# A change to a kernel

A Trainium2 kernel in Tile for eight cores. Each change is traced through the code before it is run; then its result is given, and at the end why.

## The inputs

From the reference program:

~~~python
kernel_name = 'mk_perceiver_d1_seqx_r4_1ae3d5'
~~~

The reference program's inputs, by name, type and shape, before any split over the cores:

~~~text
x: bfloat16 [2, 64, 256]
ctx_1024: bfloat16 [2, 1024, 256]
L0_xattn_Wq: bfloat16 [256, 1024]
L0_xattn_Wkv: bfloat16 [256, 2048]
L0_xattn_null_key: bfloat16 [64]
L0_xattn_null_value: bfloat16 [64]
L0_xattn_Wout: bfloat16 [1024, 256]
L0_xattn_bout: bfloat16 [256]
L0_attn_Wq: bfloat16 [256, 256]
L0_attn_Wk: bfloat16 [256, 256]
L0_attn_Wv: bfloat16 [256, 512]
L0_attn_Wg: bfloat16 [256, 512]
L0_attn_Wgk1: bfloat16 [256, 16]
L0_attn_Wgk2: bfloat16 [16, 256]
L0_attn_bgk2: bfloat16 [256]
L0_attn_Wo: bfloat16 [512, 256]
L0_attn_g_norm_weight: bfloat16 [128]
L0_ffn_wg: bfloat16 [256, 8]
L0_ffn_fc1_w: bfloat16 [8, 1024, 256]
L0_ffn_fc1_b: bfloat16 [8, 1024]
L0_ffn_fc2_w: bfloat16 [8, 1024, 256]
L0_ffn_fc2_b: bfloat16 [8, 256]
L0_ffn_ln_gamma: bfloat16 [256]
L0_ffn_ln_beta: bfloat16 [256]
~~~

## The kernel

This version passes the check below.

~~~python
import math
import ml_dtypes
import numpy as np
from concourse import bass, mybir
BF = mybir.dt.bfloat16
F32 = mybir.dt.float32
ACT = mybir.ActivationFunctionType
ALU = mybir.AluOpType
AX = mybir.AxisListType
STAGE = 0
HEAD4 = ("core_a", "core_b")
ALL8 = ("core_a", "core_b", "hbm")
def input_shard_spec():
    return {
        "ctx_1024": ("hbm", None, None),
        "L0_xattn_Wq": (None, HEAD4),
        "L0_attn_Wq": (None, HEAD4),
        "L0_attn_Wk": (None, HEAD4),
        "L0_attn_Wv": (None, HEAD4),
        "L0_attn_Wg": (None, HEAD4),
        "L0_attn_Wgk2": (None, HEAD4),
        "L0_attn_bgk2": (HEAD4,),
        "L0_ffn_fc1_w": (ALL8, None, None),
        "L0_ffn_fc1_b": (ALL8, None),
        "L0_ffn_fc2_w": (ALL8, None, None),
        "L0_ffn_fc2_b": (ALL8, None),
    }
def _constants():
    eye = np.eye(128)
    cols = {}
    parts = []
    pos = 0
    def add(name, a):
        nonlocal pos
        full = np.zeros((128, a.shape[1]))
        full[: a.shape[0]] = a
        cols[name] = (pos, pos + a.shape[1])
        parts.append(full)
        pos += a.shape[1]
    add("ident", eye)
    half = np.arange(128) // 64
    add("block", (half[:, None] == half[None, :]).astype(float))
    add("eye2", np.concatenate([np.eye(64), np.eye(64)], 0))
    t = np.arange(128)
    add("tri", (t[:, None] < t[None, :]).astype(float))
    t = np.arange(64)
    spans, masks = [], []
    for hs in (32, 16, 8, 4, 2, 1):
        mid = t // (2 * hs) * (2 * hs) + hs
        u, tt, mm = t[:, None], t[None, :], mid[None, :]
        left = (tt < mm) & (u > tt) & (u < mm)
        right = (tt >= mm) & (u >= mm) & (u <= tt)
        spans.append((left | right).astype(float))
        same = (t[:, None] // (2 * hs)) == (t[None, :] // (2 * hs))
        masks.append((same & (t[:, None] < mid[:, None]) & (t[None, :] >= mid[None, :])) * 0.125)
    add("spans", np.concatenate(spans, 1))
    diag = np.eye(64) * 0.0625
    add("masks", np.concatenate([np.concatenate(masks[:3] + [diag], 1), np.concatenate(masks[3:] + [diag], 1)], 0))
    add("iota8", np.tile(np.arange(8.0), (128, 1)))
    return np.concatenate(parts, 1).astype(ml_dtypes.bfloat16), cols
def kernel(tc, ins, outs):
    engines = {mybir.EngineType.PE, mybir.EngineType.Activation, mybir.EngineType.DVE}
    with tc.manual_schedule(engines=engines):
        _kernel(tc, {k: v[:] for k, v in ins.items()}, outs[0][:])
def _kernel(tc, ins, out):
    nc = tc.nc
    groups = [list(range(8))]
    PE, V, S, P, SP = nc.tensor, nc.vector, nc.scalar, nc.gpsimd, nc.sync
    const_np, ccols = _constants()
    const_d = nc.inline_tensor(const_np, name="consts")
    NCONST = const_np.shape[1]
    with tc.sbuf_pool(name="sb", bufs=1) as sb:
        def T(name, shape, dt=BF):
            return sb.tile(shape, dt, name=name)
        ctx = T("ctx", [128, 8, 256])
        x = T("x", [128, 256])
        idt = T("idt", [128, 128])
        cs1 = T("cs1", [128, 192])
        cst = T("cst", [128, NCONST - 320])
        wq = T("wq", [128, 2, 256])
        wk = T("wk", [128, 2, 256])
        wv = T("wv", [128, 2, 256])
        wout = T("wout", [128, 8, 256])
        nv = T("nv", [128, 128])
        nk = T("nk", [128, 1])
        aq = T("aq", [128, 2, 64])
        ak = T("ak", [128, 2, 64])
        av = T("av", [128, 2, 128])
        ag = T("ag", [128, 2, 128])
        gk1 = T("gk1", [128, 2, 16])
        gk2 = T("gk2", [16, 64])
        wo = T("wo", [128, 4, 256])
        gnw = T("gnw", [128, 1])
        f1 = T("f1", [128, 8, 256])
        f2 = T("f2", [128, 8, 256])
        wg = T("wg", [128, 2, 8])
        bout = T("bout", [1, 256])
        bgk = T("bgk", [1, 64])
        b1 = T("b1", [1, 1024])
        b2 = T("b2", [1, 256])
        gamma = T("gamma", [128, 256])
        beta = T("beta", [128, 256])
        pid_sp = nc.sync.partition_id()
        pid_v = nc.vector.partition_id()
        ctx_v = ins["ctx_1024"].rearrange("b (p c) d -> (b p) c d", p=128)
        chunk2 = lambda w: w.rearrange("(c p) n -> p c n", p=128)
        row = lambda a: a.rearrange("(o d) -> o d", o=1)
        col = lambda a: a.rearrange("(d o) -> d o", o=1)
        wkv = chunk2(ins["L0_xattn_Wkv"])
        off = (pid_sp // 2) * 256
        SP.dma_start(out=x[:], in_=ins["x"].rearrange("b t d -> (b t) d"))
        SP.dma_start(out=idt[:], in_=const_d[:, 0:128])
        SP.dma_start(out=ctx[:, 0:4], in_=ctx_v[:, 0:4])
        SP.dma_start(out=ctx[:, 4:8], in_=ctx_v[:, 4:8])
        SP.dma_start(out=wk[:], in_=wkv[:, :, bass.ds(off, 256)])
        SP.dma_start(out=wq[:], in_=chunk2(ins["L0_xattn_Wq"]))
        SP.dma_start(out=wv[:], in_=wkv[:, :, bass.ds(off + 1024, 256)])
        SP.dma_start(out=cs1[:], in_=const_d[:, 128:320])
        P.dma_start(out=nk[0:64], in_=col(ins["L0_xattn_null_key"]))
        P.dma_start(out=nk[64:128], in_=col(ins["L0_xattn_null_key"]))
        for j in range(2):
            P.dma_start(out=nv[:, 64 * j : 64 * j + 64], in_=row(ins["L0_xattn_null_value"]).to_broadcast((128, 64)))
        P.dma_start(out=gk1[:], in_=chunk2(ins["L0_attn_Wgk1"]))
        P.dma_start(out=gk2[:], in_=ins["L0_attn_Wgk2"])
        P.dma_start(out=bout[:], in_=row(ins["L0_xattn_bout"]))
        P.dma_start(out=bgk[:], in_=row(ins["L0_attn_bgk2"]))
        SP.dma_start(out=f1[:], in_=ins["L0_ffn_fc1_w"].rearrange("e (p c) d -> (e p) c d", p=128))
        SP.dma_start(out=wout[:], in_=chunk2(ins["L0_xattn_Wout"]))
        SP.dma_start(out=cst[:], in_=const_d[:, 320:])
        SP.dma_start(out=wg[:], in_=chunk2(ins["L0_ffn_wg"]))
        SP.dma_start(out=ak[:], in_=chunk2(ins["L0_attn_Wk"]))
        SP.dma_start(out=aq[:], in_=chunk2(ins["L0_attn_Wq"]))
        SP.dma_start(out=ag[:], in_=chunk2(ins["L0_attn_Wg"]))
        SP.dma_start(out=av[:], in_=chunk2(ins["L0_attn_Wv"]))
        SP.dma_start(out=gnw[:], in_=col(ins["L0_attn_g_norm_weight"]))
        SP.dma_start(out=wo[:], in_=chunk2(ins["L0_attn_Wo"]))
        SP.dma_start(out=b1[:], in_=ins["L0_ffn_fc1_b"])
        SP.dma_start(out=b2[:], in_=ins["L0_ffn_fc2_b"])
        SP.dma_start(out=f2[:], in_=ins["L0_ffn_fc2_w"].rearrange("e (p c) d -> (e p) c d", p=128))
        SP.dma_start(out=gamma[:], in_=row(ins["L0_ffn_ln_gamma"]).to_broadcast((128, 256)))
        SP.dma_start(out=beta[:], in_=row(ins["L0_ffn_ln_beta"]).to_broadcast((128, 256)))
        C = lambda n: cst[:, ccols[n][0] - 320 : ccols[n][1] - 320]
        ident = idt[:]
        tri = C("tri")
        block, eye2 = cs1[:, 0:128], cs1[:, 128:192]
        spans = C("spans")[0:64]
        masks = C("masks").rearrange("p (i t) -> p i t", i=4)
        iota8 = C("iota8")
        S.preload_act_table_set("abs_reciprocal_sqrt_and_small")
        warm = T("warm", [128, 512])
        V.memset(warm[:], 0.0)
        ones_t, nones_t, mean_t = T("ones_t", [128, 128]), T("nones_t", [128, 128]), T("mean_t", [128, 128])
        eps5 = T("eps5", [128, 1], F32)
        V.memset(eps5[:], 1e-5)
        V.memset(ones_t[:], 1.0)
        V.memset(nones_t[:], -1.0)
        V.memset(mean_t[:], 1.0 / 128)
        ones, nones, mean, ones1 = ones_t[:], nones_t[:], mean_t[:], ones_t[0:1]
        qbd = T("qbd", [128, 2, 128])
        V.memset(qbd[:], 0.0)
        def stats(src, name):
            st = T(name + "_st", [128, 6], F32)
            mv = T(name + "_mv", [128, 2], F32)
            V.bn_stats(out=st[:], in_=src)
            V.bn_aggr(out=mv[:], in_=st[:])
            return mv
        def act_rstd(mv, name):
            rs = T(name + "_rs", [128, 1], F32)
            S.activation(rs[:], mv[:, 1:2], ACT.Abs_reciprocal_sqrt, bias=eps5[:])
            return rs
        mine1 = [T(f"mine1{p}", [128, 64]) for p in range(2)]
        every1 = [T(f"every1{p}", [128, 8, 64]) for p in range(2)]
        mine2 = T("mine2", [128, 64])
        every2 = T("every2", [128, 8, 64])
        mine3 = [T(f"mine3{j}", [128, 128]) for j in range(2)]
        every3 = [T(f"every3{j}", [128, 8, 128]) for j in range(2)]
        with tc.psum_pool(name="p1", bufs=1) as p1:
            w1 = lambda name, shape, dt=F32: p1.tile(shape, dt, name=name, tag="w", bufs=3)
            s1 = lambda name, shape, dt=F32: p1.tile(shape, dt, name=name, tag="s", bufs=4)
            wu_cur = [p1.tile([128, 512], F32, name="wu")]
            def fill(n, cols=512):
                for i in range(n):
                    PE.matmul(wu_cur[0][:, 0:cols], warm[:, 0:128], warm[:, 0:cols], start=True, stop=True)
            fill(4)
            fill(1, 256)
            mv0 = stats(x[:], "ln0")
            rs0 = act_rstd(mv0, "ln0")
            S.preload_act_table_set("exp_and_others")
            nkt = T("nkt", [128, 1])
            S.activation(nkt[:], nk[:], ACT.Tanh)
            blockf = T("blockf", [128, 128], F32)
            P.tensor_copy(blockf[:], block)
            ctxT = T("ctxT", [128, 2, 8, 128])
            kT = T("kT", [128, 2, 1024])
            def ctx_tr(h):
                for d in range(2):
                    t_ps = s1("ctxT_ps", [128, 4, 128], BF)
                    for c in range(4):
                        PE.transpose(t_ps[:, c, :], ctx[:, 4 * h + c, 128 * d : 128 * d + 128], ident)
                    V.tensor_copy(ctxT[:, d, 4 * h : 4 * h + 4], t_ps[:])
            def k_proj(p, h):
                k_ps = w1("k_ps", [128, 512])
                for d in range(2):
                    PE.matmul(k_ps[:], wk[:, d, 128 * p : 128 * p + 128], ctxT[:, d, 4 * h : 4 * h + 4, :], start=d == 0, stop=d == 1)
                S.activation(kT[:, p, 512 * h : 512 * h + 512], k_ps[:], ACT.Tanh)
            selb = T("selb", [128, 64])
            V.tensor_copy(selb[:], idt[:, bass.ds((pid_v % 2) * 64, 64)])
            selr0 = T("selr0", [128, 64])
            selm0 = T("selm0", [128, 64])
            V.tensor_scalar(out=selr0[:], in0=selb[:], scalar1=rs0[:], scalar2=None, op0=ALU.mult)
            V.tensor_scalar(out=selm0[:], in0=selb[:], scalar1=mv0[:, 0:1], scalar2=rs0[:], op0=ALU.mult, op1=ALU.mult)
            ctx_tr(0)
            q_ps = w1("q_ps", [128, 512])
            for d in range(2):
                PE.matmul(q_ps[:, 64 * d : 64 * d + 64], x[:, 128 * d : 128 * d + 128], selr0[:], start=True, stop=False)
                PE.matmul(q_ps[:, 64 * d : 64 * d + 64], nones, selm0[:], start=False, stop=True)
            xnT0 = T("xnT0", [128, 2, 64])
            V.tensor_copy(xnT0[:].rearrange("p a t -> p (a t)"), q_ps[:, 0:128])
            ctx_tr(1)
            for p in range(2):
                for d in range(2):
                    PE.matmul(q_ps[:, 128 + 64 * p : 192 + 64 * p], wq[:, d, 128 * p : 128 * p + 128], xnT0[:, d, :], start=d == 0, stop=d == 1)
            for j in range(2):
                sl = slice(64 * j, 64 * j + 64)
                S.activation(qbd[sl, :, sl], q_ps[sl, 128:256].rearrange("p (a q) -> p a q", a=2), ACT.Tanh)
            k_proj(0, 0)
            k_proj(0, 1)
            k_proj(1, 0)
            mx = T("mx", [128, 2, 2], F32)
            nm = T("nm", [128, 2], F32)
            nb = T("nb", [128, 2], F32)
            ncol = T("ncol", [128, 2], F32)
            pexp = T("pexp", [128, 2, 8, 128])
            PT = T("PT", [128, 2, 8, 128])
            v_sb = T("v_sb", [128, 8, 128])
            cT = T("cT", [128, 2, 128])
            acc = T("acc", [128, 2, 2], F32)
            pn = T("pn", [128, 2], F32)
            rd = T("rd", [128, 2], F32)
            dg = T("dg", [128, 2, 64], F32)
            dgn = T("dgn", [128, 2, 128])
            rdr = T("rdr", [128, 2, 64], F32)
            s_ps = {}
            def score(p, h):
                t_ = s_ps[p, h] = s1("s_ps", [128, 512])
                PE.matmul(t_[:], qbd[:, p, :], kT[:, p, 512 * h : 512 * h + 512], start=True, stop=True)
                V.tensor_reduce(out=mx[:, p, h : h + 1], in_=t_[:], axis=AX.X, op=ALU.max)
            def row_max(p):
                V.tensor_scalar(out=nm[:, p : p + 1], in0=mx[:, p, 0:1], scalar1=mx[:, p, 1:2], scalar2=ncol[:, p : p + 1], op0=ALU.max, op1=ALU.max)
                V.tensor_scalar(out=nb[:, p : p + 1], in0=nm[:, p : p + 1], scalar1=-0.125, scalar2=None, op0=ALU.mult)
            def exp_half(p, h):
                S.activation(pexp[:, p, 4 * h : 4 * h + 4].rearrange("p c j -> p (c j)"), s_ps[p, h][:], ACT.Exp, scale=0.125, bias=nb[:, p : p + 1], accum_out=acc[:, p, h : h + 1])
            def v_proj(i):
                t_ = w1("v_ps", [128, 4, 128])
                for k in range(4):
                    for d in range(2):
                        PE.matmul(t_[:, k, :], ctxT[:, d, 4 * i + k, :], wv[:, d, 128:256], start=d == 0, stop=d == 1)
                S.copy(v_sb[:, 4 * i : 4 * i + 4], t_[:])
            def c_half(h, c_ps):
                for d in range(2):
                    for c in range(4 * h, 4 * h + 4):
                        PE.matmul(c_ps[:, d, :], ctx[:, c, 128 * d : 128 * d + 128], PT[:, 0, c, :], start=c + d == 0, stop=c == 7, skip_group_check=True)
            def p_tr(p, h):
                t_ = w1("pT_ps", [128, 4, 128], BF)
                for c in range(4):
                    PE.transpose(t_[:, c, :], pexp[:, p, 4 * h + c, :], ident)
                return t_
            def p_cp(p, h, t_):
                V.tensor_copy(PT[:, p, 4 * h : 4 * h + 4], t_[:])
            def p_tr_split(p, h):
                for k in range(2):
                    t_ = w1("pT_ps", [128, 2, 128], BF)
                    for c in range(2):
                        PE.transpose(t_[:, c, :], pexp[:, p, 4 * h + 2 * k + c, :], ident)
                    dst = PT[:, p, 4 * h + 2 * k : 4 * h + 2 * k + 2]
                    (S.copy if k else V.tensor_copy)(dst, t_[:])
            def null_exp(p):
                S.activation(pn[:, p : p + 1], ncol[:, p : p + 1], ACT.Exp, scale=0.125, bias=nb[:, p : p + 1])
                P.tensor_scalar(out=dgn[:, p], in0=ident, scalar1=pn[:, p : p + 1], scalar2=None, op0=ALU.mult)
            def den_sum(p):
                V.tensor_scalar(out=rd[:, p : p + 1], in0=acc[:, p, 0:1], scalar1=acc[:, p, 1:2], scalar2=pn[:, p : p + 1], op0=ALU.add, op1=ALU.add)
            def den_rec(p):
                V.reciprocal(rd[:, p : p + 1], rd[:, p : p + 1])
            def den_diag(p):
                V.tensor_scalar(out=dg[:, p], in0=eye2, scalar1=rd[:, p : p + 1], scalar2=None, op0=ALU.mult)
            def o_null(p, o_ps):
                PE.matmul(o_ps[:], nv[:], dgn[:, p], start=False, stop=True, skip_group_check=True)
            def o_half(h, o_ps):
                for c in range(4 * h, 4 * h + 4):
                    PE.matmul(o_ps[:], v_sb[:, c, :], PT[:, 1, c, :], start=c == 0, stop=False, skip_group_check=True)
            def r_rep(p):
                r_ps = s1("r_ps", [128, 64])
                PE.matmul(r_ps[:], blockf[:], dg[:, p], start=True, stop=True)
                S.copy(rdr[:, p], r_ps[:])
            def o_done(p, o_ps):
                for j in range(2):
                    sl = slice(64 * j, 64 * j + 64)
                    V.tensor_tensor(out=mine1[p][sl, :], in0=o_ps[sl, sl], in1=rdr[sl, p], op=ALU.mult)
            score(0, 0)
            k_proj(1, 1)
            n_ps = w1("n_ps", [128, 2])
            for p in range(2):
                PE.matmul(n_ps[:, p : p + 1], qbd[:, p, :], nkt[:], start=True, stop=True)
            S.copy(ncol[:], n_ps[:])
            score(0, 1)
            v_proj(0)
            score(1, 0)
            row_max(0)
            score(1, 1)
            v_proj(1)
            exp_half(0, 0)
            exp_half(0, 1)
            null_exp(0)
            row_max(1)
            exp_half(1, 0)
            exp_half(1, 1)
            null_exp(1)
            c_ps, o0_ps = s1("c_ps", [128, 2, 128]), s1("o_ps", [128, 128])
            o1_ps = w1("o_ps", [128, 128])
            p_cp(0, 0, p_tr(0, 0))
            p_cp(0, 1, p_tr(0, 1))
            den_sum(0)
            c_half(0, c_ps)
            den_rec(0)
            p_cp(1, 0, p_tr(1, 0))
            c_half(1, c_ps)
            S.copy(cT[:], c_ps[:])
            den_diag(0)
            den_sum(1)
            den_rec(1)
            p_tr_split(1, 1)
            den_diag(1)
            r_rep(0)
            o_half(0, o1_ps)
            for d in range(2):
                PE.matmul(o0_ps[:], wv[:, d, 0:128], cT[:, d, :], start=d == 0, stop=False, skip_group_check=True)
            o_null(0, o0_ps)
            r_rep(1)
            o_half(1, o1_ps)
            o_null(1, o1_ps)
            o_done(0, o0_ps)
            o_done(1, o1_ps)
            with tc.collective(replica_groups=groups, shared_outs=[every1[0][:], every1[1][:]], sems=2) as cc:
                inc = []
                for p in range(2):
                    inc.append(cc.remote_dma_broadcast_einops(every1[p][:], mine1[p][:], remote_sem=cc.sems[p], repeat="R p t -> S p R t"))
                for p in range(2):
                    cc.wait_inc(cc.sems[p], inc[p], acquire=[every1[p][:]])
            S.preload_act_table_set("abs_reciprocal_sqrt_and_small")
        with tc.psum_pool(name="p2", bufs=1, reuse_waits="tile") as p2:
            bank = lambda name, shape, dt=F32: p2.tile(shape, dt, name=name, tag="bank", bufs=6)
            wu_cur[0] = p2.tile([128, 512], F32, name="wu2")
            xacc = p2.tile([128, 256], F32, name="xacc", tag="xacc", bufs=1)
            PE.matmul(xacc[:], ident, x[:], start=True, stop=False, skip_group_check=True)
            PE.matmul(xacc[:], ones1, bout[:], start=False, stop=False, skip_group_check=True)
            g_ps = bank("g_ps", [16, 2, 128], BF)
            for d in range(2):
                PE.transpose(g_ps[:, d, :], gk1[:, d, :], ident)
            gk1T = T("gk1T", [16, 2, 128])
            V.tensor_copy(gk1T[:], g_ps[:])
            cs_ps = bank("cs_ps", [128, 8])
            for d in range(2):
                PE.matmul(cs_ps[:], ones, wg[:, d, :], start=d == 0, stop=d == 1)
            f1T = T("f1T", [128, 2, 8, 128])
            def f1_tr(d):
                t_ps = bank("f1T_ps", [128, 8, 128], BF)
                for c in range(8):
                    PE.transpose(t_ps[:, c, :], f1[:, c, 128 * d : 128 * d + 128], ident)
                return t_ps
            def f1_cp(d, t_ps):
                for i in range(2):
                    V.tensor_copy(f1T[:, d, 4 * i : 4 * i + 4], t_ps[:, 4 * i : 4 * i + 4])
            f1_cp(0, f1_tr(0))
            gw_ps = bank("gw_ps", [128, 2, 64])
            for d in range(2):
                PE.matmul(gw_ps[:, d, :], gk1T[:, d, :], gk2[:], start=True, stop=True)
            wgk = T("wgk", [128, 2, 64])
            V.tensor_copy(wgk[:], gw_ps[:])
            pidf = T("pidf", [128, 1], F32)
            V.tensor_copy(pidf[:], iota8[:, bass.ds(pid_v, 1)])
            cs = T("cs", [128, 8], F32)
            V.tensor_copy(cs[:], cs_ps[:])
            fill(1)
            for p in range(2):
                for g in range(4):
                    PE.matmul(xacc[:], every1[p][:, 2 * g : 2 * g + 2, :], wout[:, 2 * g + p, :], start=False, stop=p == 1 and g == 3, skip_group_check=True)
            if STAGE == 1:
                o_sb = T("o_sb", [128, 256])
                V.tensor_copy(o_sb[:], xacc[:])
                SP.dma_start(out=out.rearrange("b t d -> (b t) d"), in_=o_sb[:])
                return
            f1_ps = f1_tr(1)
            fill(3)
            mv1 = stats(xacc[:], "ln1")
            x1b = T("x1b", [128, 256])
            S.copy(x1b[:], xacc[:])
            rs1 = act_rstd(mv1, "ln1")
            S.preload_act_table_set("natural_log_exp_and_others")
            selr = T("selr", [128, 64])
            selm = T("selm", [128, 64])
            V.tensor_scalar(out=selr[:], in0=selb[:], scalar1=rs1[:], scalar2=None, op0=ALU.mult)
            V.tensor_scalar(out=selm[:], in0=selb[:], scalar1=mv1[:, 0:1], scalar2=rs1[:], op0=ALU.mult, op1=ALU.mult)
            xT_ps = bank("xT_ps", [128, 2, 64])
            for d in range(2):
                PE.matmul(xT_ps[:, d, :], x1b[:, 128 * d : 128 * d + 128], selr[:], start=True, stop=False)
                PE.matmul(xT_ps[:, d, :], nones, selm[:], start=False, stop=True)
            xnT1 = T("xnT1", [128, 2, 2, 64])
            V.tensor_copy(xnT1[:, :, 0, :], xT_ps[:])
            S.copy(xnT1[:, :, 1, :], xT_ps[:])
            f1_cp(1, f1_ps)
            fill(1)
            z_ps = bank("z_ps", [64, 64])
            PE.matmul(z_ps[:], ones1[:, 0:64], bgk[:], start=True, stop=False)
            for d in range(2):
                PE.matmul(z_ps[:], xnT1[:, d, 0, :], wgk[:, d, :], start=False, stop=d == 1)
            qk_ps = bank("qk_ps", [128, 2, 64])
            for i, w in enumerate((ak, aq)):
                for d in range(2):
                    for r in range(2):
                        PE.matmul(qk_ps[64 * r : 64 * r + 64, i, :], w[:, d, :], xnT1[:, d, 0, :], start=d == 0, stop=d == 1, skip_group_check=True)
            gt_ps = bank("gt_ps", [128, 64])
            for d in range(2):
                PE.matmul(gt_ps[:], ag[:, d, :], xnT1[:, d, 0, :], start=d == 0, stop=d == 1)
            v_ps = bank("v_ps", [128, 128])
            for d in range(2):
                PE.matmul(v_ps[:], xnT1[:, d], av[:, d, :], start=d == 0, stop=d == 1)
            za = T("za", [64, 64], F32)
            zm = T("zm", [64, 64])
            ez = T("ez", [64, 64], F32)
            lsp = T("lsp", [64, 64])
            S.activation(za[:], z_ps[:], ACT.Abs)
            V.tensor_scalar(out=zm[:], in0=z_ps[:], scalar1=0.0, scalar2=-1.0, op0=ALU.min, op1=ALU.mult)
            S.activation(ez[:], za[:], ACT.Exp, scale=-1.0)
            S.activation(lsp[:], ez[:], ACT.Ln, bias=1.0)
            d_ps = bank("d_ps", [128, 192])
            for i, w in enumerate((zm, lsp)):
                for r in range(2):
                    PE.matmul(d_ps[64 * r : 64 * r + 64, :], w[:], spans[:, 192 * r : 192 * r + 192], start=i == 0, stop=i == 1, skip_group_check=True)
            fill(3)
            KQ = T("KQ", [128, 2, 4, 64])
            KE, QE = KQ[:, 0], KQ[:, 1]
            V.tensor_copy(KQ[:, :, 3, :], qk_ps[:])
            ge = T("ge", [128, 64], F32)
            gg = T("gg", [128, 64], F32)
            gate = T("gate", [128, 64], F32)
            E = T("E", [128, 3, 64])
            S.activation(E[:].rearrange("p i t -> p (i t)"), d_ps[:], ACT.Exp, scale=-1.0 / 16.0)
            V.tensor_tensor(out=KQ[:, :, 0:3, :], in0=E[:].rearrange("p (a i) t -> p a i t", a=1).to_broadcast((128, 2, 3, 64)), in1=KQ[:, :, 3:4, :].to_broadcast((128, 2, 3, 64)), op=ALU.mult)
            vr = T("vr", [128, 128])
            S.copy(vr[:], v_ps[:])
            S.activation(ge[:], gt_ps[:], ACT.Exp, scale=-1.0)
            S.preload_act_table_set("abs_reciprocal_sqrt_and_small")
            a_ps = bank("a_ps", [128, 4, 64])
            for i in (3, 0, 1, 2):
                for r in range(2):
                    sl = slice(64 * r, 64 * r + 64)
                    PE.matmul(a_ps[sl, i, :], KE[sl, i, :], QE[sl, i, :], start=True, stop=True)
            fill(2)
            am = T("am", [128, 4, 64])
            V.tensor_tensor(out=am[:], in0=a_ps[:], in1=masks, op=ALU.mult)
            oT_ps = bank("oT_ps", [128, 64])
            for i in range(4):
                PE.matmul(oT_ps[:], vr[:], am[:, i, :], start=i == 0, stop=i == 3)
            V.tensor_scalar(out=gg[:], in0=gt_ps[:], scalar1=gnw[:], scalar2=None, op0=ALU.mult)
            V.tensor_scalar(out=ge[:], in0=ge[:], scalar1=1.0, scalar2=None, op0=ALU.add)
            V.reciprocal(ge[:], ge[:])
            V.tensor_tensor(out=gate[:], in0=gg[:], in1=ge[:], op=ALU.mult)
            fill(1, 256)
            sq = T("sq", [128, 64])
            S.activation(sq[:], oT_ps[:], ACT.Square)
            ms_ps = bank("ms_ps", [128, 64])
            PE.matmul(ms_ps[:], mean, sq[:], start=True, stop=True)
            og = T("og", [128, 64], F32)
            V.tensor_tensor(out=og[:], in0=oT_ps[:], in1=gate[:], op=ALU.mult)
            rms = T("rms", [128, 64], F32)
            S.activation(rms[:], ms_ps[:], ACT.Abs_reciprocal_sqrt, bias=eps5[:])
            V.tensor_tensor(out=mine2[:], in0=og[:], in1=rms[:], op=ALU.mult)
            with tc.collective(replica_groups=groups, shared_outs=[every2[:]], sems=1) as cc:
                (recv,) = cc.sems
                inc = cc.remote_dma_broadcast_einops(every2[:], mine2[:], remote_sem=recv, repeat="R p t -> S p R t")
                cc.wait_inc(recv, inc, acquire=[every2[:]])
            b1v = b1[:].rearrange("o (p c) -> o c p", c=8)
            h_ps = []
            for half in range(2):
                t_ = bank("h_ps", [128, 4, 128])
                h_ps.append(t_)
                for i in range(4):
                    PE.matmul(t_[:, i, :], b1v[:, 4 * half + i, :], ones1, start=i == 0, stop=False, skip_group_check=True)
            y_ps = []
            for j in range(2):
                t_ = bank("y_ps", [128, 128])
                y_ps.append(t_)
                PE.matmul(t_[:], ones1, b2[:, 128 * j : 128 * j + 128], start=True, stop=False, skip_group_check=True)
            fill(3)
            for c in range(4):
                PE.matmul(xacc[:], every2[:, 2 * c : 2 * c + 2, :], wo[:, c, :], start=False, stop=c == 3, skip_group_check=True)
            if STAGE == 2:
                o_sb = T("o_sb", [128, 256])
                V.tensor_copy(o_sb[:], xacc[:])
                SP.dma_start(out=out.rearrange("b t d -> (b t) d"), in_=o_sb[:])
                return
            mv2 = stats(xacc[:], "ln2")
            fill(3)
            x2h = T("x2h", [128, 256])
            S.copy(x2h[:], xacc[:])
            rs2 = act_rstd(mv2, "ln2")
            S.preload_act_table_set("silu_and_others")
            x2l = T("x2l", [128, 256])
            V.tensor_tensor(out=x2l[:], in0=xacc[:], in1=x2h[:], op=ALU.subtract)
            xr_ps = bank("xr_ps", [128, 2, 2, 128], BF)
            for i, src in enumerate((x2h, x2l)):
                for d in range(2):
                    PE.transpose(xr_ps[:, i, d, :], src[:, 128 * d : 128 * d + 128], ident)
            dr = T("dr", [128, 128])
            dm = T("dm", [128, 128])
            V.tensor_scalar(out=dr[:], in0=ident, scalar1=rs2[:], scalar2=None, op0=ALU.mult)
            V.tensor_scalar(out=dm[:], in0=ident, scalar1=mv2[:, 0:1], scalar2=rs2[:], op0=ALU.mult, op1=ALU.mult)
            nmr = T("nmr", [128, 1], F32)
            V.tensor_scalar(out=nmr[:], in0=mv2[:, 0:1], scalar1=rs2[:], scalar2=-1.0, op0=ALU.mult, op1=ALU.mult)
            xn_ps = bank("xn_ps", [128, 2, 128])
            for d in range(2):
                PE.matmul(xn_ps[:, d, :], x2h[:, 128 * d : 128 * d + 128], dr[:], start=True, stop=False)
                PE.matmul(xn_ps[:, d, :], nones, dm[:], start=False, stop=True)
            xrT = T("xrT", [128, 2, 2, 128])
            V.tensor_copy(xrT[:], xr_ps[:])
            lg_ps = bank("lg_ps", [128, 8])
            for i in range(2):
                for d in range(2):
                    PE.matmul(lg_ps[:], xrT[:, i, d, :], wg[:, d, :], start=i + d == 0, stop=i + d == 2)
            xnT2 = T("xnT2", [128, 2, 128])
            V.tensor_copy(xnT2[:], xn_ps[:])
            hs = T("hs", [128, 8, 128])
            def fc1(half):
                for i in range(4):
                    for d in range(2):
                        PE.matmul(h_ps[half][:, i, :], f1T[:, d, 4 * half + i, :], xnT2[:, d, :], start=False, stop=d == 1, skip_group_check=True)
            def silu(half):
                S.activation(hs[:, 4 * half : 4 * half + 4], h_ps[half][:], ACT.Silu)
            fc1(0)
            fc1(1)
            lg = T("lg", [128, 8], F32)
            V.scalar_tensor_tensor(out=lg[:], in0=cs[:], scalar=mv2[:, 0:1], in1=lg_ps[:], op0=ALU.mult, op1=ALU.subtract, reverse1=True)
            m8 = T("m8", [128, 8], F32)
            i8 = T("i8", [128, 8], mybir.dt.uint32)
            V.max(out=m8[:], in_=lg[:])
            hd = T("hd", [128, 8], F32)
            V.tensor_scalar(out=hd[:], in0=m8[:], scalar1=m8[:, 0:1], scalar2=rs2[:], op0=ALU.subtract, op1=ALU.mult)
            V.max_index(i8[:], m8[:], lg[:])
            th = T("th", [128, 8], F32)
            S.activation(th[:], hd[:], ACT.Tanh, scale=0.5)
            silu(0)
            silu(1)
            xn2 = T("xn2", [128, 256], F32)
            xhi = T("xhi", [128, 256])
            S.activation(xn2[:], xacc[:], ACT.Identity, scale=rs2[:], bias=nmr[:])
            S.copy(xhi[:], xn2[:])
            S.preload_act_table_set("abs_reciprocal_sqrt_and_small")
            mk = T("mk", [128, 2])
            V.tensor_scalar(out=mk[:], in0=i8[:, 0:2], scalar1=pidf[:], scalar2=None, op0=ALU.is_equal)
            loc_ps = bank("loc_ps", [128, 2])
            PE.matmul(loc_ps[:], tri, mk[:], start=True, stop=False, skip_group_check=True)
            PE.matmul(loc_ps[:, 1:2], ones, mk[:, 0:1], start=False, stop=True, skip_group_check=True)
            n8 = T("n8", [128, 8], F32)
            es = T("es", [128, 8], F32)
            Z = T("Z", [128, 1], F32)
            s2 = T("s2", [128, 1], F32)
            kp = T("kp", [128, 2], F32)
            wk_ = T("wk_", [128, 2], F32)
            wtok = T("wtok", [128, 1], F32)
            V.tensor_scalar(out=n8[:], in0=th[:], scalar1=-1.0, scalar2=1.0, op0=ALU.mult, op1=ALU.add)
            V.reciprocal(n8[:], n8[:])
            V.scalar_tensor_tensor(out=kp[:], in0=loc_ps[:], scalar=40.0, in1=mk[:], op0=ALU.is_lt, op1=ALU.mult)
            V.scalar_tensor_tensor(out=es[:], in0=th[:], scalar=1.0, in1=n8[:], op0=ALU.add, op1=ALU.mult)
            V.tensor_reduce(out=Z[:], in_=es[:], axis=AX.X, op=ALU.add)
            V.tensor_tensor(out=s2[:], in0=es[:, 0:1], in1=es[:, 1:2], op=ALU.add)
            V.tensor_tensor(out=wk_[:], in0=kp[:], in1=es[:, 0:2], op=ALU.mult)
            V.scalar_tensor_tensor(out=s2[:], in0=Z[:], scalar=1.1920929e-07, in1=s2[:], op0=ALU.mult, op1=ALU.max)
            V.tensor_tensor(out=wtok[:], in0=wk_[:, 0:1], in1=wk_[:, 1:2], op=ALU.add)
            V.reciprocal(s2[:], s2[:])
            for j in range(2):
                for c in range(8):
                    PE.matmul(y_ps[j][:], hs[:, c, :], f2[:, c, 128 * j : 128 * j + 128], start=False, stop=c == 7, skip_group_check=True)
                V.tensor_scalar(out=mine3[j][:], in0=y_ps[j][:], scalar1=wtok[:], scalar2=s2[:], op0=ALU.mult, op1=ALU.mult)
            with tc.collective(replica_groups=groups, shared_outs=[every3[0][:], every3[1][:]], sems=2) as cc:
                inc = []
                for j in range(2):
                    inc.append(cc.remote_dma_broadcast_einops(every3[j][:], mine3[j][:], remote_sem=cc.sems[j], repeat="R p d -> S p R d"))
                for j in range(2):
                    cc.wait_inc(cc.sems[j], inc[j], acquire=[every3[j][:]])
            xlo = T("xlo", [128, 256])
            V.tensor_tensor(out=xlo[:], in0=xn2[:], in1=xhi[:], op=ALU.subtract)
            xb = T("xb", [128, 256], F32)
            V.tensor_tensor(out=xb[:], in0=xacc[:], in1=beta[:], op=ALU.add)
            r_ps = bank("r_ps", [128, 256])
            PE.matmul(r_ps[:], ident, xhi[:], start=True, stop=False, skip_group_check=True)
            fill(2)
            PE.matmul(r_ps[:], ident, xlo[:], start=False, stop=False, skip_group_check=True)
            fill(1)
            for j in range(2):
                for r in range(8):
                    PE.matmul(r_ps[:, 128 * j : 128 * j + 128], ident, every3[j][:, r, :], start=False, stop=r == 7, skip_group_check=True)
            mv3 = stats(r_ps[:], "ln3")
            gd = T("gd", [128, 256], F32)
            V.scalar_tensor_tensor(out=gd[:], in0=r_ps[:], scalar=mv3[:, 0:1], in1=gamma[:], op0=ALU.subtract, op1=ALU.mult)
            rs3 = act_rstd(mv3, "ln3")
            fin = T("fin", [128, 256])
            V.scalar_tensor_tensor(out=fin[:], in0=gd[:], scalar=rs3[:], in1=xb[:], op0=ALU.mult, op1=ALU.add)
            SP.dma_start(out=out.rearrange("b t d -> (b t) d"), in_=fin[:])
~~~

## The check

Each version is built for the chip and then run in the instruction-level simulator with its race detector on. The run must end, and the outputs must be finite and agree with the reference within bounds. A version can fail by a data race, a semaphore race, a deadlock, NaN or inf, wrong values, a read of memory that it has not written, or a refusal by the build. The simulator fills memory that was never written with NaN and refuses most reads of bytes that still belong to an earlier tile. Tile gives a tile its slot at its first write; tiles of one tag take their slots in the order in which the code first writes them, while other ready work may be reordered; a deadlock over slots is found when the kernel is built.

## Change 1, to the kernel above

~~~diff
--- before.py
+++ after.py
@@ -164,6 +164,8 @@
             V.bn_stats(out=st[:], in_=src)
             V.bn_aggr(out=mv[:], in_=st[:])
             return mv
+        def bc(t_, n):
+            return t_[:].rearrange("p (a t) -> p a t", a=1).to_broadcast((128, 2, n))
         def act_rstd(mv, name):
             rs = T(name + "_rs", [128, 1], F32)
             S.activation(rs[:], mv[:, 1:2], ACT.Abs_reciprocal_sqrt, bias=eps5[:])
@@ -398,15 +400,18 @@
             S.preload_act_table_set("natural_log_exp_and_others")
             selr = T("selr", [128, 64])
             selm = T("selm", [128, 64])
+            V.tensor_scalar(out=selm[:], in0=selb[:], scalar1=mv1[:, 0:1], scalar2=None, op0=ALU.mult)
             V.tensor_scalar(out=selr[:], in0=selb[:], scalar1=rs1[:], scalar2=None, op0=ALU.mult)
-            V.tensor_scalar(out=selm[:], in0=selb[:], scalar1=mv1[:, 0:1], scalar2=rs1[:], op0=ALU.mult, op1=ALU.mult)
-            xT_ps = bank("xT_ps", [128, 2, 64])
-            for d in range(2):
-                PE.matmul(xT_ps[:, d, :], x1b[:, 128 * d : 128 * d + 128], selr[:], start=True, stop=False)
-                PE.matmul(xT_ps[:, d, :], nones, selm[:], start=False, stop=True)
+            xT_ps = bank("xT_ps", [128, 3, 64])
+            for d in range(2):
+                PE.matmul(xT_ps[:, d, :], x1b[:, 128 * d : 128 * d + 128], selb[:], start=d == 0, stop=False, skip_group_check=True)
+            PE.matmul(xT_ps[:, 0:2, :], nones, bc(selm, 64), start=False, stop=True, skip_group_check=True)
+            PE.matmul(xT_ps[:, 2, :], ones, selr[:], start=True, stop=True, skip_group_check=True)
             xnT1 = T("xnT1", [128, 2, 2, 64])
-            V.tensor_copy(xnT1[:, :, 0, :], xT_ps[:])
-            S.copy(xnT1[:, :, 1, :], xT_ps[:])
+            xc1 = T("xc1", [128, 2, 64], F32)
+            V.tensor_copy(xc1[:], xT_ps[:, 0:2, :])
+            for i in range(2):
+                V.tensor_tensor(out=xnT1[:, :, i, :], in0=xc1[:], in1=xT_ps[:, 2:3, :].to_broadcast((128, 2, 64)), op=ALU.mult)
             f1_cp(1, f1_ps)
             fill(1)
             z_ps = bank("z_ps", [64, 64])
@@ -444,11 +449,14 @@
             gg = T("gg", [128, 64], F32)
             gate = T("gate", [128, 64], F32)
             E = T("E", [128, 3, 64])
+            S.activation(ge[:], gt_ps[:], ACT.Exp, scale=-1.0)
+            S.activation(ge[:], ge[:], ACT.Ln, bias=1.0)
+            V.tensor_scalar(out=gg[:], in0=gt_ps[:], scalar1=gnw[:], scalar2=None, op0=ALU.mult)
             S.activation(E[:].rearrange("p i t -> p (i t)"), d_ps[:], ACT.Exp, scale=-1.0 / 16.0)
             V.tensor_tensor(out=KQ[:, :, 0:3, :], in0=E[:].rearrange("p (a i) t -> p a i t", a=1).to_broadcast((128, 2, 3, 64)), in1=KQ[:, :, 3:4, :].to_broadcast((128, 2, 3, 64)), op=ALU.mult)
             vr = T("vr", [128, 128])
+            S.activation(ge[:], ge[:], ACT.Exp, scale=-1.0)
             S.copy(vr[:], v_ps[:])
-            S.activation(ge[:], gt_ps[:], ACT.Exp, scale=-1.0)
             S.preload_act_table_set("abs_reciprocal_sqrt_and_small")
             a_ps = bank("a_ps", [128, 4, 64])
             for i in (3, 0, 1, 2):
@@ -461,9 +469,6 @@
             oT_ps = bank("oT_ps", [128, 64])
             for i in range(4):
                 PE.matmul(oT_ps[:], vr[:], am[:, i, :], start=i == 0, stop=i == 3)
-            V.tensor_scalar(out=gg[:], in0=gt_ps[:], scalar1=gnw[:], scalar2=None, op0=ALU.mult)
-            V.tensor_scalar(out=ge[:], in0=ge[:], scalar1=1.0, scalar2=None, op0=ALU.add)
-            V.reciprocal(ge[:], ge[:])
             V.tensor_tensor(out=gate[:], in0=gg[:], in1=ge[:], op=ALU.mult)
             fill(1, 256)
             sq = T("sq", [128, 64])
@@ -486,11 +491,9 @@
                 h_ps.append(t_)
                 for i in range(4):
                     PE.matmul(t_[:, i, :], b1v[:, 4 * half + i, :], ones1, start=i == 0, stop=False, skip_group_check=True)
-            y_ps = []
-            for j in range(2):
-                t_ = bank("y_ps", [128, 128])
-                y_ps.append(t_)
-                PE.matmul(t_[:], ones1, b2[:, 128 * j : 128 * j + 128], start=True, stop=False, skip_group_check=True)
+            yb = bank("y_ps", [128, 256])
+            y_ps = [yb[:, 0:128], yb[:, 128:256]]
+            PE.matmul(yb[:], ones1, b2[:], start=True, stop=False, skip_group_check=True)
             fill(3)
             for c in range(4):
                 PE.matmul(xacc[:], every2[:, 2 * c : 2 * c + 2, :], wo[:, c, :], start=False, stop=c == 3, skip_group_check=True)
@@ -504,31 +507,36 @@
             x2h = T("x2h", [128, 256])
             S.copy(x2h[:], xacc[:])
             rs2 = act_rstd(mv2, "ln2")
-            S.preload_act_table_set("silu_and_others")
+            dm = T("dm", [128, 128])
+            V.tensor_scalar(out=dm[:], in0=ident, scalar1=mv2[:, 0:1], scalar2=None, op0=ALU.mult)
             x2l = T("x2l", [128, 256])
             V.tensor_tensor(out=x2l[:], in0=xacc[:], in1=x2h[:], op=ALU.subtract)
             xr_ps = bank("xr_ps", [128, 2, 2, 128], BF)
-            for i, src in enumerate((x2h, x2l)):
-                for d in range(2):
-                    PE.transpose(xr_ps[:, i, d, :], src[:, 128 * d : 128 * d + 128], ident)
+            xrT = T("xrT", [128, 2, 2, 128])
+            xn_ps = bank("xn_ps", [128, 3, 128])
+            for d in range(2):
+                PE.matmul(xn_ps[:, d, :], x2h[:, 128 * d : 128 * d + 128], ident, start=d == 0, stop=False, skip_group_check=True)
+            PE.matmul(xn_ps[:, 0:2, :], nones, bc(dm, 128), start=False, stop=True, skip_group_check=True)
+            xc2 = T("xc2", [128, 2, 128], F32)
+            S.copy(xc2[:], xn_ps[:, 0:2, :])
+            for d in range(2):
+                PE.transpose(xr_ps[:, 0, d, :], x2h[:, 128 * d : 128 * d + 128], ident)
+            S.copy(xrT[:, 0], xr_ps[:, 0])
+            S.preload_act_table_set("silu_and_others")
+            for d in range(2):
+                PE.transpose(xr_ps[:, 1, d, :], x2l[:, 128 * d : 128 * d + 128], ident)
             dr = T("dr", [128, 128])
-            dm = T("dm", [128, 128])
             V.tensor_scalar(out=dr[:], in0=ident, scalar1=rs2[:], scalar2=None, op0=ALU.mult)
-            V.tensor_scalar(out=dm[:], in0=ident, scalar1=mv2[:, 0:1], scalar2=rs2[:], op0=ALU.mult, op1=ALU.mult)
-            nmr = T("nmr", [128, 1], F32)
-            V.tensor_scalar(out=nmr[:], in0=mv2[:, 0:1], scalar1=rs2[:], scalar2=-1.0, op0=ALU.mult, op1=ALU.mult)
-            xn_ps = bank("xn_ps", [128, 2, 128])
-            for d in range(2):
-                PE.matmul(xn_ps[:, d, :], x2h[:, 128 * d : 128 * d + 128], dr[:], start=True, stop=False)
-                PE.matmul(xn_ps[:, d, :], nones, dm[:], start=False, stop=True)
-            xrT = T("xrT", [128, 2, 2, 128])
-            V.tensor_copy(xrT[:], xr_ps[:])
-            lg_ps = bank("lg_ps", [128, 8])
+            PE.matmul(xn_ps[:, 2, :], ones, dr[:], start=True, stop=True, skip_group_check=True)
+            xnT2 = T("xnT2", [128, 2, 128])
+            V.tensor_tensor(out=xnT2[:], in0=xc2[:], in1=xn_ps[:, 2:3, :].to_broadcast((128, 2, 128)), op=ALU.mult)
+            V.tensor_copy(xrT[:, 1], xr_ps[:, 1])
+            rt_ps = bank("rt_ps", [128, 16])
+            lg_ps, loc_ps = rt_ps[:, 0:8], rt_ps[:, 8:10]
             for i in range(2):
                 for d in range(2):
-                    PE.matmul(lg_ps[:], xrT[:, i, d, :], wg[:, d, :], start=i + d == 0, stop=i + d == 2)
-            xnT2 = T("xnT2", [128, 2, 128])
-            V.tensor_copy(xnT2[:], xn_ps[:])
+                    PE.matmul(lg_ps, xrT[:, i, d, :], wg[:, d, :], start=i + d == 0, stop=i + d == 2, skip_group_check=True)
+            nmr = T("nmr", [128, 1], F32)
             hs = T("hs", [128, 8, 128])
             def fc1(half):
                 for i in range(4):
@@ -539,7 +547,7 @@
             fc1(0)
             fc1(1)
             lg = T("lg", [128, 8], F32)
-            V.scalar_tensor_tensor(out=lg[:], in0=cs[:], scalar=mv2[:, 0:1], in1=lg_ps[:], op0=ALU.mult, op1=ALU.subtract, reverse1=True)
+            V.scalar_tensor_tensor(out=lg[:], in0=cs[:], scalar=mv2[:, 0:1], in1=lg_ps, op0=ALU.mult, op1=ALU.subtract, reverse1=True)
             m8 = T("m8", [128, 8], F32)
             i8 = T("i8", [128, 8], mybir.dt.uint32)
             V.max(out=m8[:], in_=lg[:])
@@ -556,9 +564,9 @@
             S.copy(xhi[:], xn2[:])
             S.preload_act_table_set("abs_reciprocal_sqrt_and_small")
             mk = T("mk", [128, 2])
+            V.tensor_scalar(out=nmr[:], in0=mv2[:, 0:1], scalar1=rs2[:], scalar2=-1.0, op0=ALU.mult, op1=ALU.mult)
             V.tensor_scalar(out=mk[:], in0=i8[:, 0:2], scalar1=pidf[:], scalar2=None, op0=ALU.is_equal)
-            loc_ps = bank("loc_ps", [128, 2])
-            PE.matmul(loc_ps[:], tri, mk[:], start=True, stop=False, skip_group_check=True)
+            PE.matmul(loc_ps, tri, mk[:], start=True, stop=False, skip_group_check=True)
             PE.matmul(loc_ps[:, 1:2], ones, mk[:, 0:1], start=False, stop=True, skip_group_check=True)
             n8 = T("n8", [128, 8], F32)
             es = T("es", [128, 8], F32)
@@ -569,7 +577,7 @@
             wtok = T("wtok", [128, 1], F32)
             V.tensor_scalar(out=n8[:], in0=th[:], scalar1=-1.0, scalar2=1.0, op0=ALU.mult, op1=ALU.add)
             V.reciprocal(n8[:], n8[:])
-            V.scalar_tensor_tensor(out=kp[:], in0=loc_ps[:], scalar=40.0, in1=mk[:], op0=ALU.is_lt, op1=ALU.mult)
+            V.scalar_tensor_tensor(out=kp[:], in0=loc_ps, scalar=40.0, in1=mk[:], op0=ALU.is_lt, op1=ALU.mult)
             V.scalar_tensor_tensor(out=es[:], in0=th[:], scalar=1.0, in1=n8[:], op0=ALU.add, op1=ALU.mult)
             V.tensor_reduce(out=Z[:], in_=es[:], axis=AX.X, op=ALU.add)
             V.tensor_tensor(out=s2[:], in0=es[:, 0:1], in1=es[:, 1:2], op=ALU.add)
@@ -579,8 +587,8 @@
             V.reciprocal(s2[:], s2[:])
             for j in range(2):
                 for c in range(8):
-                    PE.matmul(y_ps[j][:], hs[:, c, :], f2[:, c, 128 * j : 128 * j + 128], start=False, stop=c == 7, skip_group_check=True)
-                V.tensor_scalar(out=mine3[j][:], in0=y_ps[j][:], scalar1=wtok[:], scalar2=s2[:], op0=ALU.mult, op1=ALU.mult)
+                    PE.matmul(y_ps[j], hs[:, c, :], f2[:, c, 128 * j : 128 * j + 128], start=False, stop=c == 7, skip_group_check=True)
+                V.tensor_scalar(out=mine3[j][:], in0=y_ps[j], scalar1=wtok[:], scalar2=s2[:], op0=ALU.mult, op1=ALU.mult)
             with tc.collective(replica_groups=groups, shared_outs=[every3[0][:], every3[1][:]], sems=2) as cc:
                 inc = []
                 for j in range(2):
~~~

### Trace

1. The hunks, in order.
 - A helper `bc(t_, n)` is added: a view of a tile broadcast to (128, 2, n).
 - In ln1, `selm` loses `rs1`, `xT_ps` grows to [128, 3, 64], and new `xc1` and two `tensor_tensor` fill `xnT1`.
 - The gate: `ge` goes Exp, Ln, Exp; `gg` moves earlier; the add and the `V.reciprocal` are removed.
 - Two `y_ps` banks become one `yb` [128, 256], `y_ps[j]` being APs of it.
 - In ln2, `dm` loses `rs2`, `xn_ps` is [128, 3, 128], `xc2` is new, and the `xr_ps` transposes and copies are split in two. The silu preload moves, `rt_ps` joins `lg_ps` and `loc_ps`, and the write of `nmr` is removed there while its `T("nmr", ...)` stays.
 - `lg` reads `lg_ps` as an AP.
 - After the table preload and `mk = T(...)`, the `V.tensor_scalar(out=nmr[:], ...)` reappears; `loc_ps` loses its own tile.
 - `kp`, the fc2 matmuls and `mine3` use APs.

2. ln1 in PSUM. Is the d=1 matmul with `start=False` safe? At d=0 `start=True` clears the bits of the whole 2 KiB bank and writes columns 0..63. At d=1 columns 64..127 have clear bits, so they are overwritten and their bits set. The Trainium skill's PSUM page gives this rule and names it as a usable idiom for disjoint columns. The `nones` matmul then covers 128 columns, all bits set, and adds. The matmul into `xT_ps[:, 2, :]` has `start=True`: it clears bits, not data, and nothing accumulates into columns 0..127 afterwards. Size is 192 × 4 = 768 bytes, one bank. Closed.

3. ln1 values. `nones` against `selm` gives minus the mean of the selected token in every row; `ones` against `selr` gives its rstd. The product in `xnT1` is (x − mean)·rstd, the old value. `bc(selm, 64)` is [128, 2, 64] with step 0 in the middle dim, 128 moving columns from SBUF, read only. The partition dim stays dim 0.

4. Operands of the `xnT1` multiply. Two PSUM inputs on VectorE would read the second as zeros. Here `in0=xc1[:]` is SBUF and only `in1` is PSUM, and `V.tensor_copy(xc1[:], ...)` writes `xc1` first. Could that copy read the bank while PE writes columns 128..191? Tile orders accesses of two engines to one bank of a tensor, so that closes.

5. Gate. `ge` = exp(−g), then ln(1 + ge), then exp(−that) = 1/(1 + exp(−g)). The loaded set is `natural_log_exp_and_others`, which holds exp and ln; the next preload comes after the third activation and the `vr` copy. `gg` reads `gt_ps` and `gnw`, both produced before. `gate` still follows both. `ge` is F32 throughout. Nothing is lost with the removed reciprocal.

6. `yb`. One matmul with `start=True` writes all 256 columns from `b2[:]` [1, 256] with `ones1` [1, 128]: 1024 bytes, one bank. Later matmuls for j=0 and j=1 use `start=False` on set bits and add. While j=1 accumulates, V reads `yb[:, 0:128]` for `mine3[0]`. Same bank, but same tile, so the bank tracker orders the pair. Only time is lost.

7. Slots of tag "bank", six of them, plus `wu2` and `xacc`: eight banks. After the second collective the first writes run h_ps, h_ps, yb, xn_ps, xr_ps, rt_ps, six tiles; then `r_ps`. The passing code had h, h, y, y, xr, xn, lg, loc, r. `r_ps` takes a slot whose last readers, such as `silu(0)` or the `xnT2` multiply, do not depend on `r_ps`. Earlier, the tiles before `h_ps` (`qk_ps`, `gt_ps`, `v_ps`, `d_ps`, `a_ps`, `oT_ps`, `ms_ps`) have all their readers before the collective. No cycle is seen.

8. `xn_ps`. The same pattern: `start=d == 0` writes 0..127, d=1 overwrites 128..255, the `nones` matmul adds over 256 columns, and `S.copy(xc2[:], ...)` reads. Then column group 2 is written with `start=True`; 384 × 4 = 1536 bytes, one bank. `xnT2` multiplies SBUF `xc2` by one PSUM operand. Values: (x2h − mean)·rstd, as before.

9. `xr_ps`, BF16, 512 elements, 1024 bytes. The first two transposes go to `[:, 0]`, ScalarE copies them, then two go to `[:, 1]`. Transposes overwrite and clear bits only, so `[:, 0]` keeps its data. `xrT[:, 0]` comes from S, `xrT[:, 1]` from V, both before the `lg` matmuls. `x2l` is written by V before its transposes.

10. `rt_ps`. `lg_ps` columns 0..7 open with `start=True`; the loop's stop at i+d == 2 is a flag with no hardware effect. `loc_ps` columns 8..9 open with a second `start=True`, clearing the bank's bits, but all four `lg` matmuls precede it on PE. `lg` is read by V before `mk` exists, and `loc_ps` needs `mk`. The second `loc` matmul adds in column 9, whose bit the first set. Correct.

11. `nmr`. Who writes these bytes before their first read? The tile is made by `nmr = T("nmr", [128, 1], F32)` before `hs`, without a write. Its reader is the unchanged line `S.activation(xn2[:], xacc[:], ACT.Identity, scale=rs2[:], bias=nmr[:])`, which stands after `silu(1)`. Following that come `S.copy(xhi[:], xn2[:])`, the table preload, `mk = T("mk", [128, 2])`, and only then `V.tensor_scalar(out=nmr[:], in0=mv2[:, 0:1], scalar1=rs2[:], scalar2=-1.0, ...)`. The read therefore stands before the only write.

12. Can scheduling save it? Dependencies are traced in the order the code issues accesses, so the activation gets no read-after-write edge on `nmr`; the later write gets a write-after-read edge on the activation. The write is thus held behind the read. The pool has `bufs=1` and no other tile has this name, and the code runs once, so no earlier trip left a value. The bias is either a tile without a slot, or bytes holding NaN. Going on regardless, `xn2` would feed `xhi`, `xlo`, `r_ps` and the output.

13. Weighing. The PSUM merges, slots, operands and gate algebra all close. One fault remains and it is certain on every schedule: the bias of the `xn2` activation is read before `nmr` is written. The expected first sign is a refused read of never-written memory; NaN would be its consequence, and a build objection to an unwritten tile is the less likely form. The forecast is a failure by reading unwritten memory.

Verdict before the run: it reads memory that it has not written, or goes out of bounds (chance of passing: 3 in 100).

### Result

The version read memory that it had not written, or went out of bounds.

~~~text
concourse.bass_interp.WorkerFailure: Worker process crashed during simulation: 1 (exit code 1), 2 (exit code 1), 3 (exit code 1), 4 (exit code 1), 5 (exit code 1), 6 (exit code 1), 7 (exit code 1), 8 (exit code 1)
Worker 1 raised RuntimeError: Attempt to read data for sbuf tensor nmr_636 (id: 112) accessed memory that's uninitialized
(The other workers' errors are in this exception's `raised`, and on stderr.)
~~~

## Trying a fix

Step 11 found this fault. The message's sbuf tensor nmr_636 is the tile `nmr`, uninitialized when the `xn2` activation takes `bias=nmr[:]`. The repair has to put its only write, the `V.tensor_scalar`, ahead of that activation; right after the `T("nmr", ...)` line suffices, since `mv2` and `rs2` exist there.

~~~diff
--- before.py
+++ after.py
@@ -538,4 +538,5 @@
                     PE.matmul(lg_ps, xrT[:, i, d, :], wg[:, d, :], start=i + d == 0, stop=i + d == 2, skip_group_check=True)
             nmr = T("nmr", [128, 1], F32)
+            V.tensor_scalar(out=nmr[:], in0=mv2[:, 0:1], scalar1=rs2[:], scalar2=-1.0, op0=ALU.mult, op1=ALU.mult)
             hs = T("hs", [128, 8, 128])
             def fc1(half):
@@ -565,5 +566,4 @@
             S.preload_act_table_set("abs_reciprocal_sqrt_and_small")
             mk = T("mk", [128, 2])
-            V.tensor_scalar(out=nmr[:], in0=mv2[:, 0:1], scalar1=rs2[:], scalar2=-1.0, op0=ALU.mult, op1=ALU.mult)
             V.tensor_scalar(out=mk[:], in0=i8[:, 0:2], scalar1=pidf[:], scalar2=None, op0=ALU.is_equal)
             PE.matmul(loc_ps, tri, mk[:], start=True, stop=False, skip_group_check=True)
~~~

The write of `nmr` now precedes its only reader in program order, so the activation waits for it and gets minus mean times rstd, as in the passing kernel. No tile or bank is added. The remaining risk is a fault that the crash hid: the slots of tag "bank", the merged `xT_ps`, `xn_ps`, `yb` and `rt_ps` groups, or the rounding of the unscaled `selm` and `dm`. The slots and the merged groups traced as closed, so a pass is likely. Chance of passing: 88 in 100.

The patched version passed the check.

The pass confirms that the order of write and read was the only fault the check could see; the patched version was not run on a chip. The patch cures it, adds no wait beyond the dependency that the bias needs, and keeps the merged banks and the gate rewrite. It gives up the change's late place for the `nmr` write. Any place after the `T("nmr", ...)` line and before the `xn2` activation would serve, such as just after `hd`. The two hunks were tested only together.

## Why change 1 failed

The deciding rule is that a value must be written in code order before it is read. It comes from the access history that Tile keeps and from the simulator's refusal of the read. Before the change, the write of `nmr` stood right after that of `dm`, ahead of its reader. On a chip too (not run) the activation would take whatever bytes lie there as a per-partition bias, and `xn2` feeds `xhi`, `xlo` and `r_ps`.

The trace in hindsight. Steps 11 and 12 decided it, and both hold: one looked for the writer of `nmr` and found it after the reader, the other saw that tracing order gives the read no edge. The message settles step 12's open alternative between an unplaced tile and bytes never written: the build let the version through and the simulator refused the read. The patched version, which keeps the merged banks, the gate rewrite and the PSUM broadcasts of steps 2 to 10, passed, so none of these fails the check.

To carry over. When a change moves the write of a tile down past other instructions, find every reader of that tile, including `bias=` and `scale=` operands on another engine, and confirm that the write still stands before the first read in the code.
